# A change to a kernel

A Trainium2 kernel in raw Bass. Each change is traced through the code before it is run; then its result is given, and at the end why.

## The inputs

From the reference program:

~~~python
kernel_name = 'mk_conv_preact_d2_conv_nhwc256_8068fd'
_drawn_inputs = setup_inputs
def setup_inputs(seed: int = 0):
    np.random.seed(seed)
    _w = jnp.asarray
    def _rec_inputs():
        import jax
        import jax.numpy as jnp
        _gk = jax.random.key(seed)
        x = -0.0005153 + 1.001 * jax.random.normal(jax.random.fold_in(_gk, 1), (4, 56, 56, 256), jnp.float32)
        return x
    x = _rec_inputs()
    def _L0_conv_setup():
        import jax, jax.numpy as jnp
        import numpy as np
        B, H, W, DIM = (4, 56, 56, 256)
        NUM_HEADS = 8
        HEAD_DIM = DIM // NUM_HEADS
        key = jax.random.key(seed)
        k1, k2, k3 = jax.random.split(key, 3)
        x = jax.random.normal(k1, (B, H, W, DIM), dtype=jnp.float32)
        w_qkv = jax.random.normal(k2, (DIM, 3 * NUM_HEADS * HEAD_DIM), dtype=jnp.float32) * 0.02
        w_proj = jax.random.normal(k3, (NUM_HEADS * HEAD_DIM, DIM), dtype=jnp.float32) * 0.02
        return {'x': x, 'w_qkv': w_qkv, 'w_proj': w_proj}
    _L0_conv_all = _L0_conv_setup()
    _L0_conv_in = {k: v for k, v in _L0_conv_all.items() if k in ('w_qkv', 'w_proj', )}
    del _L0_conv_all
    def _L1_conv_setup():
        import jax, jax.numpy as jnp
        import numpy as np
        key = jax.random.key(seed)
        ks = jax.random.split(key, 4)
        B, H, W, C = (4, 256, 256, 256)
        Ck = C // 8
        x = jax.random.normal(ks[0], (B, H, W, C), dtype=jnp.float32)
        Wf = jax.random.normal(ks[1], (C, Ck), dtype=jnp.float32) / np.sqrt(C)
        Wg = jax.random.normal(ks[2], (C, Ck), dtype=jnp.float32) / np.sqrt(C)
        Wh = jax.random.normal(ks[3], (C, C), dtype=jnp.float32) / np.sqrt(C)
        bf = jnp.zeros((Ck,), jnp.float32)
        bg = jnp.zeros((Ck,), jnp.float32)
        bh = jnp.zeros((C,), jnp.float32)
        return {'x': x, 'Wf': Wf, 'bf': bf, 'Wg': Wg, 'bg': bg, 'Wh': Wh, 'bh': bh}
    _L1_conv_all = _L1_conv_setup()
    _L1_conv_in = {k: v for k, v in _L1_conv_all.items() if k in ('Wf', 'bf', 'Wg', 'bg', 'Wh', 'bh', )}
    del _L1_conv_all
    return {
        "x": x,
        "L0_conv_w_qkv": _L0_conv_in["w_qkv"],
        "L0_conv_w_proj": _L0_conv_in["w_proj"],
        "L1_conv_Wf": _L1_conv_in["Wf"],
        "L1_conv_bf": _L1_conv_in["bf"],
        "L1_conv_Wg": _L1_conv_in["Wg"],
        "L1_conv_bg": _L1_conv_in["bg"],
        "L1_conv_Wh": _L1_conv_in["Wh"],
        "L1_conv_bh": _L1_conv_in["bh"],
    }
def setup_inputs(seed=0):
    import zlib
    import numpy as np
    out = dict(_drawn_inputs(seed))
    spreads = {'L1_conv_bf': (0.0, 0.1), 'L1_conv_bg': (0.0, 0.1), 'L1_conv_bh': (0.0, 0.1)}
    factors = {'L0_conv_w_qkv': 7.181, 'L0_conv_w_proj': 7.202}
    for name, (base, spread) in spreads.items():
        noise = np.random.default_rng([zlib.crc32(name.encode()), seed]).standard_normal(out[name].shape)
        drawn = base * np.exp(spread * noise) if base else spread * noise
        out[name] = jnp.asarray(drawn.astype(out[name].dtype))
    for name, factor in factors.items():
        out[name] = (out[name] * factor).astype(out[name].dtype)
    return out
~~~

## The kernel

This version passes the check below. Parts that the changes do not touch are left out, as marked.

~~~python
from contextlib import ExitStack
import concourse.bass as bass
from concourse import mybir
F32 = mybir.dt.float32
F32R = mybir.dt.float32r
BF16 = mybir.dt.bfloat16
I32 = mybir.dt.int32
ACT = mybir.ActivationFunctionType
ALU = mybir.AluOpType
AX = mybir.AxisListType
P = 128
C = 256
CH = C // P
SIDE = 56
T = SIDE * SIDE
HD = 32
HG = 4
G = 2
CW = 448
NC = T // CW
TW = 2 * SIDE
TPC = CW // TW
NT = T // TW
NK = (T + P - 1) // P
KLAST = T - (NK - 1) * P
GSIZE = C // 32
# ... lines 27 to 35 left out
def build_consts(nc, ctx):
    def sb(name, shape, dt=F32):
        return ctx.enter_context(nc.sbuf_tensor(name, shape, dt))
    k = dict(
        ident=sb("ident", [P, P]),
# ... lines 41 to 45 left out
        row_mask=sb("row_mask", [TW, TW]),
# ... lines 47 to 52 left out
    with nc.Block() as block:
        @block.gpsimd
        def _(pool):
# ... lines 56 to 67 left out
            step(nc.gpsimd.memset(k["ident"][:], 0.0))
            step(nc.gpsimd.affine_select(out=k["ident"][:], in_=k["ident"][:], compare_op=ALU.not_equal, fill=1.0,
# ... lines 70 to 77 left out
START = 1
class Turn:
# ... lines 80 to 82 left out
    def __mul__(self, n):
        if isinstance(self.value, int):
# ... lines 85 to 91 left out
def at(turn):
    return turn.value + turn.offset if isinstance(turn, Turn) else turn
class GroupNorm:
    def __init__(self, nc, sb, sem, k, psum):
# ... lines 96 to 99 left out
        self.spread_t = sb("spread", [P, CH])
# ... lines 101 to 114 left out
    def aggregate(self, dve, b):
        dve.wait_ge(self.stat_done, START + CH * NC * (b + 1))
        dve.sem_inc(self.gate, 1)
        for ch in range(CH):
            self.nc.vector.bn_aggr(self.moments[:, ch, :], self.chunk_stats[:, ch, :, :]) \
                .then_inc(self.aggregated, 1)
    def average_means(self, pe, b):
        pe.wait_ge(self.aggregated, START + CH * (b + 1))
        self.nc.tensor.matmul(self.psum[:, 0:CH], self.k["group_avg"][:], self.moments[:, :, 0],
                              start=True, stop=True).then_inc(self.means_avg, 1)
    def spread(self, dve, b):
        v = self.nc.vector
        dve.wait_ge(self.means_avg, START + 1 * (b + 1))
        v.tensor_copy(self.mean[:], self.psum[:, 0:CH]).then_inc(self.spread_done, 1)
        dve.wait_ge(self.spread_done, START + 3 * b + 1)
        v.tensor_tensor(self.off[:], self.moments[:, :, 0], self.mean[:], ALU.subtract) \
            .then_inc(self.spread_done, 1)
        dve.wait_ge(self.spread_done, START + 3 * b + 2)
        v.tensor_tensor(self.spread_t[:], self.off[:], self.off[:], ALU.mult).then_inc(self.spread_done, 1)
        dve.wait_ge(self.spread_done, START + 3 * b + 3)
        v.tensor_tensor(self.var[:], self.spread_t[:], self.moments[:, :, 1], ALU.add) \
            .then_inc(self.var_done, 1)
    def average_spread(self, pe, b):
        pe.wait_ge(self.var_done, START + 2 * b + 1)
        self.nc.tensor.matmul(self.psum[:, CH:2 * CH], self.k["group_avg"][:], self.var[:],
                              start=True, stop=True).then_inc(self.spread_avg, 1)
# ... lines 141 to 148 left out
    def norm(self, dst, src, c, ch):
        s = slice(c * CW, (c + 1) * CW)
        return self.nc.vector.tensor_scalar(dst, src[:, ch, s], self.mean[:, ch:ch + 1],
                                            self.rstd_t[:, ch:ch + 1], ALU.subtract, ALU.mult)
def three_passes(nc, out, left, right, first=True, last=True):
# ... lines 154 to 156 left out
    return nc.tensor.matmul(out, ll, rh, start=False, stop=last)
def part_a(nc, k, B, x, w_qkv, d):
# ... lines 159 to 162 left out
    with ExitStack() as ctx:
# ... lines 164 to 169 left out
        bank = [ctx.enter_context(nc.psum_tensor(f"a_bank{i}", [P, 512], F32)) for i in range(8)]
        bank_t, bank_q, bank_n, bank_v = bank[0:2], bank[2:5], bank[5], bank[6:8]
        x_in = sb("x_in", [TW, NT, C])
# ... lines 173 to 176 left out
        w = sb("w", [P, CH, 3 * C])
        w_high = sb("w_high", [P, CH, 3 * C], F32R)
        w_low = sb("w_low", [P, CH, 3 * C], F32R)
# ... lines 180 to 190 left out
        normed = sem("normed")
# ... lines 192 to 197 left out
        gn = GroupNorm(nc, sb, sem, k, bank_n)
        x_tok = x.rearrange("b h w c -> b (h w) c").rearrange("b (t p) c -> b p t c", p=TW)
# ... lines 200 to 203 left out
        MEANS, SPREAD_PE, SPREAD_DVE, VARIANCE, NORM0 = 16, 19, 17, 19, 21
        with nc.Block() as block:
            @block.sync
            def _(sp):
                for s in sems:
                    sp.sem_inc(s, START)
                def load_x(b, c):
                    sp.dma_start(x_in[:, c * TPC:(c + 1) * TPC, :], x_tok[at(b), :, c * TPC:(c + 1) * TPC, :]) \
                        .then_inc(x_loaded[c], 16)
                def image(b, more):
                    sp.wait_ge(t_act, START + NC * (b + 1))
                    sp.wait_ge(t_dve, START + NC * (b + 1))
                    sp.dma_start(d["xT"][at(b)].rearrange("h p t -> p h t"), xT[:]).then_inc(x_stored, 16)
                    if more:
                        for c in range(NC):
                            load_x(b + 1, c)
                    for c in range(NC):
                        for j in range(4):
                            dst = d["q" if j < 2 else "k"][at(b), j % 2]
                            n = (4 * c + j) % PR
                            sp.wait_ge(q_low, START + NQ * b + 4 * c + j + 1)
                            sp.dma_start(dst[:, :, c * CW:(c + 1) * CW].rearrange("s p t -> p s t"),
                                         parts[:, n].bitcast(F32)).then_inc(part_stored[n], 16)
                    for k0, k1 in zip(V_PIECE, V_PIECE[1:]):
                        sp.wait_ge(v_act, START + VA * b + (k1 + 1) // 2)
                        sp.wait_ge(v_dve, START + VD * b + k1 // 2)
                        sp.dma_start(d["v"][at(b), :, :, k0:k1, :].rearrange("g p k n -> p g k n"),
                                     v_st[:, :, k0:k1, :]).then_inc(v_stored, 16)
                for c in range(NC):
                    load_x(0, c)
                    if c == 0:
                        sp.dma_start(w[:], w_qkv.rearrange("(h p) n -> p h n", p=P)).then_inc(w_loaded, 16)
                with sp.Fori(0, B - 1) as i:
                    b = Turn(sp, i)
                    image(b, True)
                image(B - 1, False)
# ... lines 240 to 244 left out
            def _(pe):
                def transposes(b, c):
                    pe.wait_ge(x_loaded[c], START + 16 * (b + 1))
                    for ch, freed in ((0, t_act), (1, t_dve)):
                        if not (isinstance(b, int) and b == 0 and c == 0):
                            pe.wait_ge(freed, START + NC * b + c)
                        for t in range(TPC):
                            last = nc.tensor.transpose(bank_t[ch][:, t * TW:(t + 1) * TW],
                                                       x_in[:, c * TPC + t, ch * P:(ch + 1) * P],
                                                       k["ident"][0:TW, 0:TW])
                        last.then_inc(t_done, 1)
# ... lines 256 to 260 left out
                def q_and_k(b):
                    for i in range(NQ):
# ... lines 263 to 266 left out
                        ws, xs = slice(j * P, (j + 1) * P), slice(c * CW, (c + 1) * CW)
                        for ch in range(CH):
                            last = three_passes(nc, bank_q[i % 3][:, 0:CW], (w_high[:, ch, ws], w_low[:, ch, ws]),
                                                (xn_high[:, ch, xs], xn_low[:, ch, xs]), ch == 0, ch == CH - 1)
                        last.then_inc(q_done, 1)
                        if i >= 3:
                            head_norms(b, i - 3)
                def values(b, more):
                    for kt in range(NK):
# ... lines 276 to 280 left out
                        xs, ws = slice(kt * P, kt * P + m), slice(2 * C, 3 * C)
                        for ch in range(CH):
                            last = three_passes(nc, bank_v[kt % 2][0:m, 0:C], (xn_high[:, ch, xs], xn_low[:, ch, xs]),
                                                (w_high[:, ch, ws], w_low[:, ch, ws]), ch == 0, ch == CH - 1)
                        last.then_inc(v_done, 1)
                        if more and kt in CHUNK_AFTER:
                            transposes(b + 1, CHUNK_AFTER[kt])
                        if more and kt == MEANS:
                            pe.wait_ge(max_taken, START + NQ * (b + 1))
                            gn.average_means(pe, b + 1)
                        if more and kt == SPREAD_PE:
                            gn.average_spread(pe, b + 1)
                for c in range(NC):
                    transposes(0, c)
                gn.average_means(pe, 0)
                gn.average_spread(pe, 0)
# ... lines 297 to 305 left out
                for g in range(G):
                    for ch in range(CH):
                        last = nc.tensor.matmul(bank_n[:, g * B:(g + 1) * B],
                                                w[:, ch, C + g * P:C + (g + 1) * P], k["xn_mean"][:, ch, 0:B],
                                                start=ch == 0, stop=ch == CH - 1)
                last.then_inc(end_pe, 1)
# ... lines 312 to 315 left out
            def _(act):
                def evacuate_x(b, c):
                    if c == 0 and not isinstance(b, int):
                        act.wait_ge(normed, START + CH * NC * b)
# ... lines 320 to 322 left out
                def split_x(b, c):
                    act.wait_ge(normed, START + CH * (NC * b + c + 1))
                    if c:
                        act.wait_ge(v_done, START + NK * b)
                    elif not isinstance(b, int):
                        act.wait_ge(v_done, START + NK * b + -NK + -(-CW // P))
                    s = slice(c * CW, (c + 1) * CW)
# ... lines 330 to 350 left out
                def evacuate_v(b, more):
                    act.wait_ge(v_stored, START + VS * b)
                    for kt in range(NK):
                        if kt % 2 == 0:
                            m = keys(kt)
                            act.wait_ge(v_done, START + NK * b + kt + 1)
                            nc.scalar.copy(v_st[0:m, :, kt, :],
                                           bank_v[0][0:m, 0:C].rearrange("p (g n) -> p g n", g=G)).then_inc(v_act, 1)
                        if more and kt in CHUNK_AFTER:
                            evacuate_x(b + 1, CHUNK_AFTER[kt])
                        if more and kt == NORM0 + 1:
# ... lines 362 to 375 left out
            def _(pool):
                def split_x(b):
                    for c in range(NC):
                        pool.wait_ge(x_high, START + NC * b + c + 1)
                        s = slice(c * CW, (c + 1) * CW)
# ... lines 381 to 384 left out
                gn.rstd(pool, 0)
                with pool.Fori(0, B - 1) as i:
                    b = Turn(pool, i)
                    split_x(b)
                    pool.wait_ge(normed, START + CH * NC * (b + 1))
                    gn.rstd(pool, b + 1)
# ... lines 391 to 395 left out
            def _(dve):
                v = nc.vector
                def evacuate_x(b, c):
                    if c == 0 and not isinstance(b, int):
                        dve.wait_ge(normed, START + CH * NC * b)
# ... lines 401 to 404 left out
                    gn.stats(xT, c, 0)
                    dve.wait_ge(t_dve, START + NC * b + c + 1)
                    gn.stats(xT, c, 1)
                def norm(b, c):
                    if c == 0:
                        dve.wait_ge(gn.rstd_done, START + 1 * (b + 1))
                        v.tensor_tensor(k["xn_mean"][:, :, at(b)], gn.off[:], gn.rstd_t[:], ALU.mult) \
                            .then_inc(mean_saved, 1)
                    dve.wait_ge(x_low, START + NC * b + max(0, c - XR + 1))
                    for ch in range(CH):
                        gn.norm(xn[:, c % XR, ch, :], xT, c, ch).then_inc(normed, 1)
# ... lines 416 to 435 left out
                def values(b, more):
                    dve.wait_ge(v_stored, START + VS * b)
                    for kt in range(1, NK, 2):
                        dve.wait_ge(v_done, START + NK * b + kt + 1)
                        v.tensor_copy(v_st[:, :, kt, :], bank_v[1][:, 0:C].rearrange("p (g n) -> p g n", g=G)) \
                            .then_inc(v_dve, 1)
                        if more and kt in CHUNK_AFTER:
                            evacuate_x(b + 1, CHUNK_AFTER[kt])
                            if CHUNK_AFTER[kt] == NC - 1:
                                gn.aggregate(dve, b + 1)
                        if more and kt == SPREAD_DVE:
                            gn.spread(dve, b + 1)
                        if more and kt == VARIANCE:
                            gn.variance(dve, b + 1)
                        if more and kt == NORM0:
# ... lines 451 to 453 left out
                gn.aggregate(dve, 0)
                gn.spread(dve, 0)
                gn.variance(dve, 0)
# ... lines 457 to 482 left out
                v.tensor_reduce(worst[:, 0:1], w[:, :, 2 * C:3 * C], AX.XY, ALU.max, apply_absolute_value=True) \
# ... lines 484 to 491 left out
def part_b(nc, k, B, d):
    NP = 2 * NK
    U = G * NC
    SLOTS = 3
# ... lines 496 to 502 left out
    with ExitStack() as ctx:
# ... lines 504 to 509 left out
        scores = ctx.enter_context(nc.psum_tensor("b_scores", [P, SLOTS, 2, 512], F32))
        out_ps = ctx.enter_context(nc.psum_tensor("b_out", [P, 512], F32))
        sum_ps = ctx.enter_context(nc.psum_tensor("b_sum", [P, 512], F32))
# ... lines 513 to 542 left out
        def loads(sp, pairs):
            def load_k(b, g):
                for n in range(PIECES):
                    kt0, kt1 = PIECE[n], PIECE[n + 1]
                    cols = slice(kt0 * P, min(kt1 * P, T))
# ... lines 548 to 562 left out
            def image(b, more):
                first = Turn(sp, U * b)
                sp.wait_ge(scored, START + pairs * first)
                sp.wait_ge(pv_done, START + NK * (first + 1))
                load_k(b, 1)
                for l in range(U):
                    u = first + l
                    sp.wait_ge(scored, START + pairs * u)
                    if l + 1 < U:
                        load_q(b, l + 1)
                    elif more:
                        load_q(b + 1, 0)
                    else:
                        sp.sem_inc(q_loaded[0], 64)
                    if l == NC:
                        sp.wait_ge(pv_done, START + NK * (u + 1))
                        if more:
                            load_k(b + 1, 0)
                        else:
                            sp.sem_inc(k_loaded[0][0], 64)
                    g, c = divmod(l, NC)
                    sp.wait_ge(out_copied, START + 1 * (u + 1))
                    sp.dma_start(d["att"][at(b), g, :, c * CW:(c + 1) * CW], res[:, l % 2, 0, :]) \
                        .then_inc(res_stored[l % 2], 16)
                    sp.wait_ge(sum_copied, START + 1 * (u + 1))
                    sp.dma_start(d["sums"][at(b), g, :, c * CW:(c + 1) * CW], res[0:P:HD, l % 2, 1, :]) \
                        .then_inc(res_stored[l % 2], 16)
            load_q(0, 0)
            load_k(0, 0)
            with sp.Fori(0, B - 1) as i:
                b = Turn(sp, i)
                image(b, True)
            image(B - 1, False)
            for s in range(2):
                sp.wait_ge(res_stored[s], START + 32 * (U // 2) * B)
        def score_pair(g, slot, p):
            kt, hp = divmod(p, 2)
            m = keys(kt)
            for e in range(2):
                h = 2 * hp + e
                last = nc.tensor.matmul(scores[0:m, p % SLOTS, e, 0:CW], k_st[g][:, h, kt * P:kt * P + m],
                                        q_st[:, slot, h, :], start=True, stop=True)
            last.then_inc(scored, 1)
        def weighted_values(pe, u, g, kt):
# ... lines 607 to 609 left out
            for h in range(HG):
                last = nc.tensor.matmul(out_ps[h * HD:(h + 1) * HD, 0:CW], v_st[g][:, kt, h * HD:(h + 1) * HD],
                                        prob[:, kt % RING, h, :], start=kt == 0, stop=kt == NK - 1)
            last.then_inc(pv_done, 1)
# ... lines 614 to 620 left out
        def row_sums(pe, u, slot, j):
# ... lines 622 to 625 left out
            for h in range(HG):
                last = nc.tensor.matmul(sum_ps[h * HD:(h + 1) * HD, 0:CW], k["ones"][:], half[:, h, :],
                                        start=j == 0, stop=j == NG - 1)
            last.then_inc(summed, 1)
# ... lines 630 to 632 left out
        def add_probs(dve, u, slot, kt):
# ... lines 634 to 637 left out
            for hp in range(2):
                hs = slice(2 * hp, 2 * hp + 2)
# ... lines 640 to 659 left out
        with nc.Block() as block:
# ... lines 661 to 666 left out
            def _(pe):
                image = []
                def fast():
                    def unit(g, u, slot, use, ahead):
                        def score(p):
                            if p == NP:
                                pe.wait_ge(q_loaded[1 - slot], START + 64 * (use + 1 + (slot == 1)))
                                if ahead is not None:
                                    k_piece(ahead, image[0] + (ahead == 0), 0)
# ... lines 676 to 681 left out
                            if p % 2 == 0 and p // 2 in PIECE:
                                k_piece(g, image[0], PIECE.index(p // 2))
# ... lines 684 to 692 left out
                    def values_of(g, u, slot, kt):
                        if kt in PIECE:
                            pe.wait_ge(v_loaded[g][PIECE.index(kt)], START + 16 * (image[0] + 1))
# ... lines 696 to 705 left out
                    with pe.Fori(0, B) as i:
                        b = Turn(pe, i)
                        image[:] = [b]
                        image_units(pe, b, unit)
                def exact():
                    def unit(g, u, slot, use, ahead):
                        pe.wait_ge(q_loaded[slot], START + 64 * (use + 1))
                        for n in range(PIECES):
                            pe.wait_ge(k_loaded[g][n], START + 64 * (image[0] + 1))
                            pe.wait_ge(v_loaded[g][n], START + 16 * (image[0] + 1))
# ... lines 716 to 733 left out
                    with pe.Fori(0, B) as i:
                        b = Turn(pe, i)
                        image[:] = [b]
# ... lines 737 to 777 left out
            def _(dve):
# ... lines 779 to 786 left out
                def exact():
                    def unit(g, u, slot, use, ahead):
                        for p in range(NP):
# ... lines 790 to 792 left out
                            hs = slice(2 * hp, 2 * hp + 2)
# ... lines 794 to 801 left out
                        for p in range(NP + 2 * 2):
                            if p < NP:
                                kt, hp = divmod(p, 2)
                                m = keys(kt)
                                hs = slice(2 * hp, 2 * hp + 2)
# ... lines 807 to 833 left out
def part_c(nc, k, B, d, w_proj, Wf, bf, Wg, bg, Wh, bh, out):
    with ExitStack() as ctx:
# ... lines 836 to 841 left out
        bank = [ctx.enter_context(nc.psum_tensor(f"c_bank{i}", [P, 512], F32)) for i in range(8)]
        bank_p, bank_fg, bank_s, bank_h, bank_o = bank[0:2], bank[2], bank[3], bank[4:6], bank[6:8]
        CK = Wf.shape[1]
# ... lines 845 to 850 left out
        flat = sb("flat", [P, B, G * HG * T // P])
        yT = sb("yT", [P, CH, T])
# ... lines 853 to 855 left out
        y_nat = sb("y_nat", [TW, NT, C])
        fg = sb("fg", [CK, 2, 2, CW])
        sig = sb("sig", [TW, 2, TPC, TW])
        weights = sb("weights", [TW, 2, TPC, TW])
        h_sb = sb("h_sb", [TW, 2, TPC, C])
        z = sb("z", [TW, 2, TPC, C])
        FG, H_, WN = C, C + 2 * CK, 2 * C + 2 * CK
        w_all = sb("w_all", [P, CH, WN])
        w_high = sb("w_high", [P, CH, WN], F32R)
        w_low = sb("w_low", [P, CH, WN], F32R)
        bias_fg = sb("bias_fg", [2 * CK, 1])
        bias_h = sb("bias_h", [TW, 2, C])
        w_loaded = sem("w_loaded")
        x_loaded = [sem(f"x_loaded{c}") for c in range(NC)]
        att_loaded = [sem(f"att_loaded{c}") for c in range(NC)]
        sums_loaded = [sem(f"sums_loaded{b}") for b in range(B)]
        w_split = sem("w_split")
        inv_done, att_done = sem("inv_done"), sem("att_done")
        att_split_high, att_split = sem("att_split_high"), sem("att_split")
        yn_split_high, yn_split = sem("yn_split_high"), sem("yn_split")
        inv_stored = [sem(f"inv_stored{b}") for b in range(B)]
        p_done, y_done, normed = sem("p_done"), sem("y_done"), sem("normed")
        tr_done, tr_read = sem("tr_done"), sem("tr_read")
        fg_done, fg_read, s_done, sig_done, masked = (sem("fg_done"), sem("fg_read"), sem("s_done"),
                                                      sem("sig_done"), sem("masked"))
        h_done, h_read, o_done, z_done = sem("h_done"), sem("h_read"), sem("o_done"), sem("z_done")
# ... lines 882 to 888 stand in the diff
        def slot_users(c):
            return max(0, c - 1)
        with nc.Block() as block:
            @block.sync
# ... lines 893 to 899 stand in the diff
                        .then_inc(att_loaded[c], 16)
                    for h in range(HG):
# ... lines 902 to 909 stand in the diff
                def store(b, c):
                    sp.wait_ge(z_done, START + NP2 * b + 2 * (c + 1))
                    sp.dma_start(out_tok[at(b), :, c * TPC:(c + 1) * TPC, :], z[:, c % 2]).then_inc(z_stored[c % 2], 16)
# ... lines 913 to 921 stand in the diff
                sp.dma_start(w_all[:, :, H_:], Wh.rearrange("(h p) n -> p h n", p=P)).then_inc(w_loaded, 16)
                sp.dma_start(bias_fg[0:CK], bf.rearrange("(p a) -> p a", a=1)).then_inc(w_loaded, 16)
                sp.dma_start(bias_fg[CK:], bg.rearrange("(p a) -> p a", a=1)).then_inc(w_loaded, 16)
# ... lines 925 to 940 stand in the diff
                image(B - 1, False)
                sp.wait_ge(z_stored[0], START + 16 * ((NC + 1) // 2) * B)
                sp.wait_ge(z_stored[1], START + 16 * (NC // 2) * B)
            @block.tensor
            def _(pe):
                def project(b, c):
                    pe.wait_ge(att_split, START + NC * b + c + 1)
                    for ch in range(CH):
                        pe.wait_ge(y_done, START + NP2 * b + max(0, 2 * c + ch - 1))
                        ws = slice(ch * P, (ch + 1) * P)
                        for g in range(G):
                            last = three_passes(nc, bank_p[ch][:, 0:CW], (w_high[:, g, ws], w_low[:, g, ws]),
# ... lines 953 to 976 stand in the diff
                    for ch in range(CH):
                        last = three_passes(nc, bank_fg[0:2 * CK, 0:CW], (w_high[:, ch, FG:H_], w_low[:, ch, FG:H_]),
                                            (yn_high[:, c % HR, ch, :], yn_low[:, c % HR, ch, :]),
                                            ch == 0, ch == CH - 1)
                    last.then_inc(fg_done, 1)
                    for e in range(2):
                        pe.wait_ge(h_read, START + NP2 * b + max(0, 2 * c + e - 1))
                        for t in range(2):
                            ts = slice((2 * e + t) * TW, (2 * e + t + 1) * TW)
                            for ch in range(CH):
                                last = three_passes(nc, bank_h[e][0:TW, t * C:(t + 1) * C],
                                                    (yn_high[:, c % HR, ch, ts], yn_low[:, c % HR, ch, ts]),
                                                    (w_high[:, ch, H_:], w_low[:, ch, H_:]), ch == 0, ch == CH - 1)
                        last.then_inc(h_done, 1)
                    pe.wait_ge(fg_read, START + 2 * (NC * b + c + 1))
                    pe.wait_ge(sig_done, START + NC * b + c)
                    for t in range(TPC):
                        ts = slice(t * TW, (t + 1) * TW)
# ... lines 995 to 1028 stand in the diff
                image(B - 1, False)
            @block.scalar
            def _(act):
                def split_att(b, c):
                    act.wait_ge(att_done, START + G * (NC * b + c + 1))
                    act.wait_ge(p_done, START + NP2 * b + 2 * before(c, AR))
                    nc.scalar.copy(att_high[:, c % AR], att[:, c % AR]).then_inc(att_split_high, 1)
                def split_yn(b, c):
# ... lines 1037 to 1068 stand in the diff
                image(B - 1, False)
            @block.gpsimd
            def _(pool):
                def image(b, more):
                    gn.rstd(pool, b)
                    for c in range(NC):
                        if more:
                            divide(b + 1, c)
                        pool.wait_ge(sig_done, START + NC * b + c + 1)
                        pool.wait_ge(o_done, START + NP2 * b + 2 * slot_users(c))
                        nc.gpsimd.tensor_tensor(weights[:, c % 2], sig[:, c % 2],
                                                k["row_mask"][0:TW, None, :].broadcast_to([TW, TPC, TW]),
                                                ALU.mult).then_inc(masked, 1)
                def divide(b, c):
                    pool.wait_ge(att_loaded[c], START + 80 * (b + 1))
                    for g in range(G):
                        s = att[:, c % AR, g, :]
                        nc.gpsimd.tensor_tensor(s, s, inv[:, c % AR, g, :], ALU.mult).then_inc(att_done, 1)
                for c in range(NC):
                    divide(0, c)
                with pool.Fori(0, B - 1) as i:
                    b = Turn(pool, i)
                    image(b, True)
                image(B - 1, False)
            @block.vector
            def _(dve):
                v = nc.vector
                def split_att(b, c):
                    dve.wait_ge(att_split_high, START + NC * b + c + 1)
                    v.tensor_tensor(att_low[:, c % AR], att[:, c % AR], att_high[:, c % AR].bitcast(F32), ALU.subtract) \
                        .then_inc(att_split, 1)
                def split_yn(b, c):
                    dve.wait_ge(yn_split_high, START + NC * b + c + 1)
                    v.tensor_tensor(yn_low[:, c % HR], yn[:, :, c * CW:(c + 1) * CW],
                                    yn_high[:, c % HR].bitcast(F32), ALU.subtract).then_inc(yn_split, 1)
                def add_residual(b, c):
                    dve.wait_ge(x_loaded[c], START + 16 * (b + 1))
                    for ch in range(CH):
                        s = yT[:, ch, c * CW:(c + 1) * CW]
                        dve.wait_ge(p_done, START + NP2 * b + 2 * c + ch + 1)
                        v.tensor_tensor(s, bank_p[ch][:, 0:CW], s, ALU.add).then_inc(y_done, 1)
                    for ch in range(CH):
# ... lines 1111 to 1117 stand in the diff
                    dve.wait_ge(yn_split, START + NC * b)
# ... lines 1119 to 1124 stand in the diff
                        dve.wait_ge(h_done, START + NP2 * b + 2 * c + e + 1)
                        v.tensor_tensor(h_sb[:, c % 2, 2 * e:2 * e + 2, :],
                                        bank_h[e][0:TW, :].rearrange("p (t c) -> p t c", c=C), bias_h[:], ALU.add) \
                            .then_inc(h_read, 1)
                def results(b, c):
                    users = (NC + 1) // 2 if c % 2 == 0 else NC // 2
                    dve.wait_ge(z_stored[c % 2], START + 16 * (users * b + c // 2))
                    for e in range(2):
                        t = TPC * c + 2 * e
                        dve.wait_ge(o_done, START + NP2 * b + 2 * c + e + 1)
                        v.tensor_tensor(z[:, c % 2, 2 * e:2 * e + 2, :],
                                        bank_o[e][0:TW, :].rearrange("p (t c) -> p t c", c=C),
# ... lines 1137 to 1168 stand in the diff
                image(B - 1, False)
def build(nc, x, w_qkv, w_proj, Wf, bf, Wg, bg, Wh, bh, out):
    B = x.shape[0]
    nc.disable_value_cache = True
    d = dict(
        xT=nc.dram_tensor("xT_scratch", (B, CH, P, T), F32).ap(),
        q=nc.dram_tensor("q_scratch", (B, G, 2, P, T), F32).ap(),
        k=nc.dram_tensor("k_scratch", (B, G, 2, P, T), F32).ap(),
        v=nc.dram_tensor("v_scratch", (B, G, P, NK, P), F32).ap(),
        att=nc.dram_tensor("att_scratch", (B, G, P, T), F32).ap(),
        sums=nc.dram_tensor("sums_scratch", (B, G, HG, T), F32).ap(),
        inv=nc.dram_tensor("inv_scratch", (B, G, HG, T), F32).ap(),
    )
    with ExitStack() as ctx:
        k = build_consts(nc, ctx)
        part_a(nc, k, B, x, w_qkv, d)
        part_b(nc, k, B, d)
        part_c(nc, k, B, d, w_proj, Wf, bf, Wg, bg, Wh, bh, out)
_INS = ["x", "L0_conv_w_qkv", "L0_conv_w_proj", "L1_conv_Wf", "L1_conv_bf", "L1_conv_Wg", "L1_conv_bg",
        "L1_conv_Wh", "L1_conv_bh"]
def kernel(**inputs):
    import numpy as _np
    import concourse.bacc as _bacc
    from concourse import mybir as _mybir
    from concourse.bass_utils import run_bass_kernel_spmd as _run
# ... lines 1194 to 1202 left out
~~~

## The check

Each version is built for the chip and then run in the instruction-level simulator with its race detector on. The run must end, and the outputs must be finite and agree with the reference within bounds. A version can fail by a data race, a semaphore race, a deadlock, NaN or inf, wrong values, a read of memory that it has not written, or a refusal by the build. The simulator fills memory that was never written with NaN and refuses most reads of bytes that still belong to an earlier tile.

## Change 1, to the kernel above

~~~diff
--- before.py
+++ after.py
@@ -882,7 +882,7 @@
         z_stored = [sem(f"z_stored{s}") for s in range(2)]
         gn = GroupNorm(nc, sb, sem, k, bank_p[0])
         NP2 = NT // 2
-        MEANS, SPREAD = 4, 7
+        LAG = 1
         out_tok = out.rearrange("b h w c -> b (h w) c").rearrange("b (t p) c -> b p t c", p=TW)
         def before(c, slots):
             return max(0, c - slots + 1)
@@ -893,7 +893,7 @@
             def _(sp):
                 for s in sems:
                     sp.sem_inc(s, START)
-                def load(b, c):
+                def load_att(b, c):
                     s = slice(c * CW, (c + 1) * CW)
                     sp.wait_ge(att_split, START + NC * b + before(c, AR))
                     sp.dma_start(att[:, c % AR], d["att"][at(b), :, :, s].rearrange("g p t -> p g t")) \
@@ -902,8 +902,10 @@
                         src = d["inv"][at(b), :, h:h + 1, s].rearrange("g a t -> a g t")
                         sp.dma_start(inv[h * HD:(h + 1) * HD, c % AR], src.broadcast_to([HD, G, CW])) \
                             .then_inc(att_loaded[c], 16)
+                def load_x(b, c):
+                    s = slice(c * CW, (c + 1) * CW)
                     if not (isinstance(b, int) and b == 0):
-                        sp.wait_ge(normed, START + NP2 * b)
+                        sp.wait_ge(normed, START + NP2 * (b + -1) + CH * (c + 1))
                         sp.wait_ge(tr_done, START + NP2 * b)
                     sp.dma_start(yT[:, :, s], d["xT"][at(b), :, :, s].rearrange("h p t -> p h t")) \
                         .then_inc(x_loaded[c], 16)
@@ -913,9 +915,13 @@
                 def image(b, more):
                     for c in range(NC + 2):
                         if more and c < NC:
-                            load(b + 1, c)
+                            load_att(b + 1, c)
+                        if more and 0 < c <= NC:
+                            load_x(b + 1, c - 1)
                         if c >= 2:
                             store(b, c - 2)
+                spread = lambda t: t.rearrange("g h t -> (g h t)").rearrange("(p n) -> p n", p=P)
+                sp.dma_start(flat[:, 0, :], spread(d["sums"][0])).then_inc(sums_loaded[0], 16)
                 sp.dma_start(w_all[:, :, 0:C], w_proj.rearrange("(h p) n -> p h n", p=P)).then_inc(w_loaded, 16)
                 sp.dma_start(w_all[:, :, FG:FG + CK], Wf.rearrange("(h p) n -> p h n", p=P)).then_inc(w_loaded, 16)
                 sp.dma_start(w_all[:, :, FG + CK:H_], Wg.rearrange("(h p) n -> p h n", p=P)).then_inc(w_loaded, 16)
@@ -925,16 +931,22 @@
                 for e in range(2):
                     sp.dma_start(bias_h[:, e, :], bh.rearrange("(a n) -> a n", a=1).broadcast_to([TW, C])) \
                         .then_inc(w_loaded, 16)
-                spread = lambda t: t.rearrange("g h t -> (g h t)").rearrange("(p n) -> p n", p=P)
-                for b in range(B):
-                    sp.dma_start(flat[:, b, :], spread(d["sums"][b])).then_inc(sums_loaded[b], 16)
-                for b in range(B):
+                def store_inv(b):
                     sp.wait_ge(inv_done, START + b + 1)
                     sp.dma_start(spread(d["inv"][b]), flat[:, b, :]).then_inc(inv_stored[b], 16)
-                for b in range(B):
+                for b in range(1, B):
+                    sp.dma_start(flat[:, b, :], spread(d["sums"][b])).then_inc(sums_loaded[b], 16)
+                load_x(0, 0)
+                store_inv(0)
+                sp.wait_ge(inv_stored[0], START + 16)
+                for c in range(NC):
+                    load_att(0, c)
+                    if c:
+                        load_x(0, c)
+                for b in range(1, B):
+                    store_inv(b)
+                for b in range(1, B):
                     sp.wait_ge(inv_stored[b], START + 16)
-                for c in range(NC):
-                    load(0, c)
                 with sp.Fori(0, B - 1) as i:
                     b = Turn(sp, i)
                     image(b, True)
@@ -953,24 +965,19 @@
                                                 (att_high[:, c % AR, g, :], att_low[:, c % AR, g, :]),
                                                 g == 0, g == G - 1)
                         last.then_inc(p_done, 1)
-                def transposes(b):
-                    for i in range(NP2):
-                        pe.wait_ge(y_done, START + NP2 * b + 2 * (i // 2 + 1))
-                        if i < 2:
-                            pe.wait_ge(z_done, START + NP2 * b)
-                        else:
-                            pe.wait_ge(tr_read, START + NP2 * b + i - 1)
-                        for e in range(2):
+                def transposes(b, c):
+                    pe.wait_ge(y_done, START + NP2 * b + 2 * (c + 1))
+                    for e in range(2):
+                        if not (isinstance(b, int) and b == 0):
+                            pe.wait_ge(z_done, START + NP2 * (b + -1) + 2 * (c + LAG - 1) + e + 1)
+                        pe.wait_ge(tr_read, START + NP2 * b + max(0, 2 * c + e - 1))
+                        for t in range(2):
+                            i = 2 * e + t
                             for ch in range(CH):
-                                t = 2 * i + e
-                                last = nc.tensor.transpose(bank_o[i % 2][0:TW, e * C + ch * P:e * C + (ch + 1) * P],
-                                                           yT[:, ch, t * TW:(t + 1) * TW], k["ident"][:])
+                                n = c * CW + i * TW
+                                last = nc.tensor.transpose(bank_o[e][0:TW, t * C + ch * P:t * C + (ch + 1) * P],
+                                                           yT[:, ch, n:n + TW], k["ident"][:])
                         last.then_inc(tr_done, 1)
-                        if i == MEANS:
-                            pe.wait_ge(y_done, START + NP2 * (b + 1))
-                            gn.average_means(pe, b)
-                        if i == SPREAD:
-                            gn.average_spread(pe, b)
                 def f_g_h_scores(b, c):
                     pe.wait_ge(yn_split, START + NC * b + c + 1)
                     pe.wait_ge(fg_read, START + 2 * (NC * b + c))
@@ -995,34 +1002,45 @@
                         last = nc.tensor.matmul(bank_s[0:TW, ts], fg[:, c % 2, 1, ts], fg[:, c % 2, 0, ts],
                                                 start=True, stop=True)
                     last.then_inc(s_done, 1)
-                def weighted_h(b, c):
+                def weighted_h(b, c, more):
                     pe.wait_ge(masked, START + NC * b + c + 1)
                     pe.wait_ge(h_read, START + NP2 * b + 2 * (c + 1))
                     for e in range(2):
                         i = 2 * c + e
-                        if i < 2:
-                            pe.wait_ge(tr_read, START + NP2 * (b + 1))
-                        else:
+                        if i >= 2:
                             pe.wait_ge(z_done, START + NP2 * b + i - 1)
+                        pe.wait_ge(tr_read, START + NP2 * (b + 1) + (2 * max(0, c + 1 - LAG) if more else 0))
                         for t in range(2):
                             last = nc.tensor.matmul(bank_o[e][0:TW, t * C:(t + 1) * C],
                                                     weights[:, c % 2, 2 * e + t, :], h_sb[:, c % 2, 2 * e + t, :],
                                                     start=True, stop=True)
                         last.then_inc(o_done, 1)
+                def averages(b):
+                    pe.wait_ge(y_done, START + NP2 * (b + 1))
+                    gn.average_means(pe, b)
                 def image(b, more):
-                    transposes(b)
                     for c in range(NC):
                         f_g_h_scores(b, c)
                         if c:
-                            weighted_h(b, c - 1)
-                            if more:
-                                project(b + 1, c - 1)
-                    weighted_h(b, NC - 1)
+                            weighted_h(b, c - 1, more)
+                        if more:
+                            project(b + 1, c)
+                            if c >= LAG:
+                                transposes(b + 1, c - LAG)
+                    weighted_h(b, NC - 1, more)
                     if more:
-                        project(b + 1, NC - 1)
+                        averages(b + 1)
+                        for c in range(NC - LAG, NC):
+                            transposes(b + 1, c)
+                        gn.average_spread(pe, b + 1)
                 pe.wait_ge(w_split, START + 2)
                 for c in range(NC):
                     project(0, c)
+                    if c:
+                        transposes(0, c - 1)
+                averages(0)
+                transposes(0, NC - 1)
+                gn.average_spread(pe, 0)
                 with pe.Fori(0, B - 1) as i:
                     b = Turn(pe, i)
                     image(b, True)
@@ -1037,32 +1055,39 @@
                     act.wait_ge(normed, START + CH * (NC * b + c + 1))
                     act.wait_ge(h_done, START + NP2 * b + 2 * before(c, HR))
                     nc.scalar.copy(yn_high[:, c % HR], yn[:, :, c * CW:(c + 1) * CW]).then_inc(yn_split_high, 1)
-                def image(b, more):
-                    act.wait_ge(z_done, START + NP2 * b)
-                    for i in range(NP2):
+                def evacuate_y(b, c):
+                    for i in (2 * c, 2 * c + 1):
                         act.wait_ge(tr_done, START + NP2 * b + i + 1)
                         nc.scalar.copy(y_nat[:, 2 * i:2 * i + 2, :],
                                        bank_o[i % 2][0:TW, :].rearrange("p (t c) -> p t c", c=C)).then_inc(tr_read, 1)
-                        if i in (NP2 - 3, NP2 - 1):
-                            split_yn(b, int(i == NP2 - 1))
+                def image(b, more):
+                    split_yn(b, 0)
+                    split_yn(b, 1)
                     for c in range(NC):
                         act.wait_ge(fg_done, START + NC * b + c + 1)
                         act.wait_ge(s_done, START + NC * b + slot_users(c))
                         for n in range(2):
                             nc.scalar.activation(fg[:, c % 2, n, :], bank_fg[n * CK:(n + 1) * CK, 0:CW], ACT.Identity,
                                                  bias=bias_fg[n * CK:(n + 1) * CK, :]).then_inc(fg_read, 1)
-                        if c + 2 < NC:
-                            split_yn(b, c + 2)
+                        if more:
+                            split_att(b + 1, c)
                         act.wait_ge(s_done, START + NC * b + c + 1)
                         act.wait_ge(masked, START + NC * b + slot_users(c))
                         nc.scalar.activation(sig[:, c % 2].rearrange("p t n -> p (t n)"), bank_s[0:TW, 0:CW],
                                              ACT.Sigmoid).then_inc(sig_done, 1)
-                        if more:
-                            split_att(b + 1, c)
+                        if c + 2 < NC:
+                            split_yn(b, c + 2)
+                        if more and c >= LAG:
+                            evacuate_y(b + 1, c - LAG)
+                    for c in range(NC - LAG, NC) if more else ():
+                        evacuate_y(b + 1, c)
                 act.wait_ge(w_loaded, START + 16 * 8)
                 nc.scalar.copy(w_high[:], w_all[:]).then_inc(w_split, 1)
-                for c in range(NC):
-                    split_att(0, c)
+                for c in range(NC + 2):
+                    if c < NC:
+                        split_att(0, c)
+                    if c >= 2:
+                        evacuate_y(0, c - 2)
                 with act.Fori(0, B - 1) as i:
                     b = Turn(act, i)
                     image(b, True)
@@ -1111,7 +1136,6 @@
                         dve.wait_ge(y_done, START + NP2 * b + 2 * c + ch + 1)
                         gn.stats(yT, c, ch)
                 def norm(b):
-                    gn.aggregate(dve, b)
                     gn.spread(dve, b)
                     gn.variance(dve, b)
                     dve.wait_ge(gn.rstd_done, START + 1 * (b + 1))
@@ -1119,6 +1143,8 @@
                     for c in range(NC):
                         for ch in range(CH):
                             gn.norm(yn[:, ch, c * CW:(c + 1) * CW], yT, c, ch).then_inc(normed, 1)
+                        if c in (1, 3):
+                            split_yn(b, c // 2)
                 def h_rows(b, c):
                     dve.wait_ge(o_done, START + NP2 * b + 2 * slot_users(c))
                     for e in range(2):
@@ -1137,32 +1163,34 @@
                                         y_nat[:, t:t + 2, :], ALU.add).then_inc(z_done, 1)
                 def image(b, more):
                     norm(b)
-                    split_yn(b, 0)
-                    split_yn(b, 1)
                     dve.wait_ge(tr_read, START + NP2 * (b + 1))
                     for c in range(NC):
                         h_rows(b, c)
+                        if more:
+                            split_att(b + 1, c)
                         if c:
                             results(b, c - 1)
                         if c + 2 < NC:
                             split_yn(b, c + 2)
                         if more:
-                            if c:
-                                add_residual(b + 1, c - 1)
-                            split_att(b + 1, c)
+                            add_residual(b + 1, c)
+                    if more:
+                        gn.aggregate(dve, b + 1)
                     results(b, NC - 1)
-                    if more:
-                        add_residual(b + 1, NC - 1)
-                for b in range(B):
+                def invert(b):
                     dve.wait_ge(sums_loaded[b], START + 16)
                     v.reciprocal(flat[:, b, :], flat[:, b, :]).then_inc(inv_done, 1)
+                invert(0)
                 dve.wait_ge(w_split, START + 1)
                 v.tensor_tensor(w_low[:], w_all[:], w_high[:].bitcast(F32), ALU.subtract).then_inc(w_split, 1)
                 for c in range(NC):
                     split_att(0, c)
                     if c:
                         add_residual(0, c - 1)
+                    if 1 <= c < B:
+                        invert(c)
                 add_residual(0, NC - 1)
+                gn.aggregate(dve, 0)
                 with dve.Fori(0, B - 1) as i:
                     b = Turn(dve, i)
                     image(b, True)
~~~

### Trace

1. The hunks in order.
   - `MEANS, SPREAD` becomes `LAG = 1`.
   - SP: `load` is split into `load_att` (att, inv) and `load_x` (yT). The yT wait becomes `normed` per chunk plus `tr_done`.
   - SP `image`: `load_x(b + 1, c - 1)` trails `load_att` by a step. In the prologue, image 0's sums are loaded, inverted and stored first, the others later.
   - PE: `transposes(b, c)` goes per chunk into bank_o, for image b+1 inside image b. `weighted_h` gets its `tr_read` wait for every chunk. `averages` runs at the tail.
   - ACT: `evacuate_y` per chunk into y_nat; `split_att` and `split_yn` swap places around the sigmoid.
   - DVE: `aggregate` moves to the end of the image before, `split_yn` moves into `norm`, `split_att` and `add_residual` move within the trip, `invert` is spread out.

2. Sizes: T=3136, CW=448, NC=7, TW=112, TPC=4, NT=28, NP2=14, CH=2. AR, HR and B's ring shapes stand in left-out lines; B is 4 from the input shape. `before(c, slots)` counts the users that must be finished. `MEANS` and `SPREAD` have no printed use left in part_c, and part_a binds its own.

3. yT reload. Does `load_x(b+1, c)` overwrite live data? It waits `normed` >= START + 14b + 2(c+1), which is `norm(b)` through chunk c, both channels. It also waits `tr_done` >= START + 14(b+1), which is every transpose of image b. The stats reads precede norm through `stat_done`, `aggregated`, `means_avg` and `rstd_done`. The in-place residual precedes the stats. Nothing else printed reads yT. For b=0 no wait is needed. Closed.

4. bank_o now alternates between two images. PE order in image b, trip c: f_g_h(c), weighted_h(c-1), project(b+1,c), transposes(b+1,c-1).
   - transposes(b+1,c) follows weighted_h(b,c). Its wait is `NP2 * (b + -1) + 2 * (c + LAG - 1) + e + 1` with the callee's b one higher: 14b + 2c + e + 1. For c=0, e=0 that is count 1, results(b,0) first half, which read bank_o[0]. For c=6, e=1 it is 14. Both are exact.
   - Its `tr_read` is 2c+e-1: c=3, e=1 gives 6, and evacuation index 5 is the previous evacuation of bank_o[1]. Exact.
   - weighted_h(b,c) follows transposes(b+1,c-1). Its `tr_read` is 14(b+1)+2c: c=0 gives all of image b, c=3 gives 6 more, c=6 gives 12 more. The z_done wait i-1 covers the previous results.
   - In the last image the addend is 0, and no later transposes exist. So PE, ACT and DVE never meet in a bank.
   Within a bank the transposes write disjoint columns and weighted_h uses `start=True, stop=True`. The Trainium skill's PSUM page says a start matmul clears only has_written bits, and no accumulation is open here.

5. y_nat. ACT's `evacuate_y(b+1,c)` writes `2*i:2*i+2` with i=2c+e, so rows 4c+2e and the next. results(b,c) reads `t = TPC*c + 2*e`, the same rows. The write follows `tr_done`, whose transposes waited for exactly that z_done. Reads in image b+1 wait `tr_read` >= START + 14(b+2). The column slice `n = c*CW + i*TW` with i=2e+t and the output column t*C agree with that layout. Right data, ordered.

6. bank_p[0] also holds the group averages. `averages(b+1)` waits y_done 14(b+2), so all residual reads are over. average_spread waits var_done, after DVE read the means. Can project(b+2,0) hit the bank while `variance` still reads it? project waits att_split of chunk 0 of b+2. DVE issues that after norm(b+1), which waited `rstd_done`, and f_g_h(b+1,0) needs yn_split, also after norm. Only the inside of rstd is left out, but its completion wait is printed. Closed.

7. Group-norm state. `aggregate(b+1)` now runs before results(b,6). It writes moments; the readers for b (average_means, spread) ended before norm(b) through var_done and rstd_done. mean and rstd are untouched until the next norm. chunk_stats of b were aggregated before image b began. The `gate` increment still occurs once per image; no printed line waits on it, and part_a likewise aggregates b+1 ahead of the next image.

8. split_yn inside `norm`. After c=1 DVE waits yn_split_high 7b+1; ACT's split needs normed 2 and h_done 14b, both met. After c=3 it needs the second copy: normed 4, met. ACT is at the image start by then, since its tail `evacuate_y(b,6)` depends only on transposes(b,6), which precede average_spread on PE. yn_low's ring is freed by h_done through ACT's wait. yn chunks written later are disjoint from those being read.

9. Deadlock, steady trip t, walked by engine.
   - DVE: h_rows(t) needs h_done from f_g_h(t) and o_done of t-2. split_att(b+1,t) needs ACT trip t, placed after the fg activations only. results(t-1) needs weighted_h(t-1). split_yn(t+2) needs ACT after the sigmoid. add_residual(t) needs project(t) and x_loaded[t].
   - PE trip t: f_g_h needs fg_read (before ACT's split_att) and sig_done t; weighted_h(t-1) needs tr_read 2(t-1), from ACT trip t-1; project(t) needs DVE split_att(t), before results; transposes(t-1) needs results(t-1) and add_residual(t-1), neither after this trip.
   - ACT: the sigmoid needs s_done t+1, from f_g_h(t). With HR=2, split_yn(t+2) needs h_done 2(t+1), from f_g_h(t) too. evacuate_y(t-1) comes last.
   - Pool: divide(t) needs sig_done t and weighted_h(t-3), both earlier.
   - SP: load_x(b+1,t) is at step t+1, behind store(t-2), whose results(t-2) are in DVE trip t-1. load_att(t+1) with AR=2 needs att_split of chunk t-1, even with AR=1 that of chunk t, which precedes add_residual(t).
   No cycle appears.

10. Tail. DVE trip 6 does add_residual(b+1,6), aggregate, results(b,6). PE does weighted_h(b,6) (tr_read 12 from ACT trip 6), averages, transposes(b+1,6) (z_done 13, 14), average_spread. The last waits for DVE's next norm, which needs only means_avg, issued earlier. At the last image the `more` branches drop out everywhere together, and the counts stay at 14B.

11. Prologue. `w_loaded` still gets eight loads. SP stores inverse 0 after `invert(0)`, the first DVE work, and waits `inv_stored[0]` 17 before `load_att(0, c)`. Do the later inverses block? SP reaches store_inv(1..3) after all image-0 loads; DVE inverts 1 to 3 at trips c=1 to 3, each on its own sums semaphore. All inv_stored waits precede the loop. PE project(0,c) then transposes(0,c-1): the latter needs evacuate(0,c-2), ACT step c after split_att(0,c), which needs projections no later than c-1. DVE add_residual(0,c-1) needs project(0,c-1). It flows; after c=6 the last residual, aggregate(0) and averages(0) follow.

12. Operands: transposes are fp32 `[128,112]` to `[112,128]` in PSUM, with `k["ident"]`, in the form used before; no new tensor is allocated. `b + -1` is Turn arithmetic in partly left-out code; `b + 1` and a negative addend `+ -NK` are printed uses. The conditional iterable in ACT's tail parses.

13. The riskiest access is the transposes of image b+1 into bank_o between two weighted_h of image b. The z_done wait of 14b+2c+e+1 and the `tr_read` wait of 2·max(0, c+1-LAG) close it. No fault was found; residual doubt lies in unseen lines (rstd, gate, AR and HR). The forecast is a pass.

Verdict before the run: it passes the check (chance of passing: 88 in 100).

### Result

The version passed the check.

## Why change 1 passed

A near version deadlocked:

~~~text
DeadlockException: Deadlock detected!
simulate(): machine quiescent with 7 timeline(s) still parked — deadlock:
  Core 0: PE waits for DVE, DVE waits for PE.
  The program has branches, so an instruction said to be still to come may never run.
  Core 0: PE is stuck at I-80530 (FusedRegOps, just before kernel.py:978): c_z_done (Sem233) is 3 and must be >= 6. DVE I-73836 (TensorTensor, kernel.py:1159) adds 1 on each pass of its loop, and DVE is stuck in that loop at I-73888; 27 more instructions would add to it.
[cut]
~~~

From that version to this one (the hunks that bear on the fault; 10 others are left out):

~~~diff
--- before.py
+++ after.py
@@ -970,5 +970,5 @@
                     for e in range(2):
                         if not (isinstance(b, int) and b == 0):
-                            pe.wait_ge(z_done, START + NP2 * (b + -1) + min(NP2, 2 * (c + 1 + LAG) + e + 1))
+                            pe.wait_ge(z_done, START + NP2 * (b + -1) + 2 * (c + LAG - 1) + e + 1)
                         pe.wait_ge(tr_read, START + NP2 * b + max(0, 2 * c + e - 1))
                         for t in range(2):
~~~

The change puts image b+1's transposes into `bank_o` between the `weighted_h` calls of image b. So `transposes(b+1,c)` must wait until `results(b,c)` has read the bank, and for nothing that PE itself produces later. The line that holds this is `NP2 * (b + -1) + 2 * (c + LAG - 1) + e + 1`. With LAG = 1 and the callee's image one higher it is 14b + 2c + e + 1. `weighted_h(b,c)`, which feeds that result, stands before these transposes on PE.

The near version asked for `min(NP2, 2 * (c + 1 + LAG) + e + 1)`. For image 1, c=0, e=0 that is 5, and with START 6, the message's ">= 6". The count was 3, that is START plus both halves of `results(0,0)`. The fifth increment is the first half of `results(0,2)`, which needs `weighted_h(0,2)`, issued by PE in trip 3. PE was parked in trip 1. DVE's own wait is likely `h_done` in `h_rows(0,2)`, whose matmuls PE issues in trip 2; the message does not name it.

The rule comes from the code and the message: an engine working through its stream in order cannot wait on a count that depends on its own later instruction.

On a chip. No chip run of this version is shown, and a pass in the simulator leaves that open.

The trace in hindsight. Step 4 decided it: its counts 14b + 1 at c=0, e=0 and 14b + 14 at c=6, e=1 are right, and steps 9 and 10 confirm, for the trips and for the tail at c=6, that they are reached without a later PE instruction.

Step 6 is false in "needs yn_split, also after norm": `split_yn(b, c // 2)` now runs inside `norm`, after c=1 and c=3. It still follows the `rstd_done` wait, so its conclusion stands; step 8 has the place right. Step 6 is also false in "Only the inside of rstd is left out": the body of `variance`, which reads the bank, is not printed either.

Steps 6 and 7 rested on left-out lines for `variance` and rstd, and steps 8, 9 and 11 on unseen ring sizes AR and HR. The pass settles these doubts for the simulator only.

To carry over. When the next image's work is interleaved into the current image on one in-order engine, compute each new semaphore wait for the first trip and check that the instruction feeding that count stands earlier on the waiting engine.
